# A change to a kernel

A Trainium2 kernel in raw Bass. Each change is traced through the code before it is run; then its result is given, and at the end why.

## The inputs

From the reference program:

~~~python
kernel_name = 'mk_seq_postln_d1_jaxref_r8_8279a6'
~~~

The reference program's inputs, by name, type and shape:

~~~text
L0_attn_hidden_states: float32 [8, 512, 256]
L0_attn_Wq: float32 [256, 256]
L0_attn_Wk: float32 [256, 256]
L0_attn_Wv: float32 [256, 256]
L0_attn_Wo: float32 [256, 256]
L0_attn_Wg1: float32 [8, 256]
L0_attn_Wg2: float32 [256, 8]
L0_attn_o_norm_weight: float32 [8]
L0_ffn_shared_w1: float32 [2, 256, 176]
L0_ffn_shared_b1: float32 [2, 176]
L0_ffn_shared_w2: float32 [2, 176, 256]
L0_ffn_shared_b2: float32 [2, 256]
L0_ffn_routed_w1: float32 [16, 256, 176]
L0_ffn_routed_b1: float32 [16, 176]
L0_ffn_routed_w2: float32 [16, 176, 256]
L0_ffn_routed_b2: float32 [16, 256]
L0_ffn_centroids: float32 [16, 256]
L0_ffn_bias: float32 [16]
~~~

## The kernel

This version passes the check below. Parts that the changes do not touch are left out, as marked.

~~~python
import struct
from contextlib import ExitStack
import concourse.bass as bass
from concourse import mybir
from concourse.alu_op_type import AluOpType as ALU
ACT = mybir.ActivationFunctionType
AX = mybir.AxisListType
F32 = mybir.dt.float32
F16 = mybir.dt.float16
BF16 = mybir.dt.bfloat16
I32 = mybir.dt.int32
P = 128
B, S, D = 8, 512, 256
H, HD = 32, 8
CHUNK, TOPK = 32, 4
NCH = S // CHUNK
NT = S // P
KT = D // P
CPT = P // CHUNK
KORDER = (0, 1, 3, 2)
HG = 4
NG = H // HG
SLOTS = 4
HW = 64
CR = SLOTS * HD
QW = D + D + D + HD
NE, NS, DF, KR = 16, 2, 176, 4
FS, FR = NS * DF, NE * DF
NSH = 3
CHUNKS = [(0, P), (P, P), (2 * P, FS - 2 * P)] + [(FS + P * i, P) for i in range(FR // P)]
NC = len(CHUNKS)
SCALE = HD ** -0.5
BIG = 1e30
PAD = -3e38
CHOSEN = 3e38
TOPW = NCH + 5
UNIT = 2.0 ** 15
OFF = 2.0 ** 15
ROOT = 0x5F3759DF
MOFF = {3: 0, 2: 512, 0: 896, 1: 1024}
POFF = {0: 0, 1: 512, 3: 896, 2: 1024}
SW = 1280
NU = 5
TU = NG * NU
RING = 2
PAIRS = ((0, 1, 0, 1, 0), (2, 1, 0, 2, 1), (0, 1, 2, 0, 1), (2, 0, 1, 2, 1))
BACK = ((2, 2, 2, 2, 2), (3, 3, 3, 3, 3), (3, 2, 4, 3, 3), (3, 3, 3, 3, 2))
C_FIRST, C_TOPK, C_MAX, C_BIAS = (0, 3), (3, 11), (11, 23), (23, 25)
MAX_STEPS = 2
MU = TU // MAX_STEPS
MC = (C_MAX[1] - C_MAX[0]) // MAX_STEPS
DEALT = [(c, part) for c in range(MC) for part in range(7)]
def dealt(u):
    return DEALT[u * len(DEALT) // MU:(u + 1) * len(DEALT) // MU]
C_ID, C_COS, C_SIN, C_AVG, C_BM, C_GM, C_SM, C_ONW, C_RB, C_B1 = 0, 128, 144, 160, 164, 180, 244, 308, 309, 325
C_W = C_B1 + NC
H_ID, H_IND, H_SM, H_RST = 0, 128, 192, 256
H_W = H_RST + H * CPT * (2 + 3 + 4)
G_ID, G_CQ, G_W = 0, 128, 384
ROW_G1 = 64
GRING = 4
R_SEL, R_MAX = CR, CR + NCH
UNITS2 = struct.unpack("f", struct.pack("ee", UNIT, UNIT))[0]
def gate_pieces(c):
    f0 = (c - NSH) * P
    cut = min(P, DF - f0 % DF)
    return [(0, cut, f0 // DF)] + ([(cut, P, f0 // DF + 1)] if cut < P else [])
def gates_landed(m, c):
    g = m * (NC - NSH) + c - NSH
    return sum(len(gate_pieces(NSH + n % (NC - NSH))) for n in range(g % GRING, g + 1, GRING))
GP = 2 * NE + NS
def build(nc, xT_d, x_d, wa_d, wg2_d, wo_d, w1_d, w2_d, cent_d, b2_d, cf_d, ch_d, cg_d, out_d, gates_d, rows_d):
    with ExitStack() as ctx:
        def sb(name, shape, dt=F32):
            return ctx.enter_context(nc.sbuf_tensor(name, shape, dt))
        def sem(name):
            return ctx.enter_context(nc.semaphore(name))
        W1 = sb("W1", [P, 2, KT, FS + FR], F16)
        W2 = sb("W2", [P, 2, NC, D], F16)
        WA = sb("WA", [P, KT, QW])
        WO = sb("WO", [P, KT, D])
        CENT = sb("CENT", [P, 2, KT, NE], F16)
        WG2 = sb("WG2", [P, D])
        CF = sb("CF", [P, C_W])
        CH = sb("CH", [P, H_W], F16)
        CG = sb("CG", [P, G_W], BF16)
        xT = sb("xT", [P, KT, S])
        UK = sb("UK", [P, 6144])
        UQ = sb("UQ", [P, HG * SW])
        EK = UK[:, 0:4096].bitcast(F16).rearrange("p (t h w) -> p t h w", t=NT, h=H)
        rot = UK[:, 4096:6144].rearrange("p (t c) -> p t c", t=NT)
        EQ = UQ[:, 0:4096].bitcast(F16).rearrange("p (t h w) -> p t h w", t=NT, h=H)
        PT = (UK[:, 0:HG * SW].rearrange("p (h w) -> p h w", h=HG),
              UQ[:, :].rearrange("p (h w) -> p h w", h=HG))
        ropeb = sb("ropeb", [P, 2 * D])
        KB = ropeb[:, :].rearrange("p (k d) -> p k d", k=KT)
# ... lines 97 to 100 left out
        eg = qT[:, :, :].rearrange("p k s -> p (k s)").rearrange("p (t d) -> p t d", t=NT)
        gmask = sb("gmask", [P, H, NCH])
        flag = sb("flag", [P, 3, H * NCH], F16)
        negm = flag[:, 0, 0:2 * NT * H].bitcast(F32).rearrange("p (t h) -> p t h", t=NT)
        stage_sel = (flag[:, 1:3, :], gmask[:, :, :].rearrange("p h n -> p (h n)").bitcast(F16).rearrange("p (q s) -> p q s", q=2))
# ... lines 106 to 108 left out
        rep = sb("rep", [P, H, TOPW])
        cbias = sb("cbias", [P, NT, H, NCH], F16)
        qET = sb("qET", [P, H // 2, S], F16)
        qf = qET[:, :, :].rearrange("p a s -> p (a s)").bitcast(F32)
        aT = qf[:, 0:1024].rearrange("p (k s) -> p k s", k=KT)
        kz = sb("kz", [P, H // 2, S], F16)
        CM = sb("CM", [P, H, SW // CHUNK])
        cmf = CM[:, :, :].rearrange("p h c -> p (h c)")
# ... lines 117 to 127 left out
        CENTF = er[:, 0:KT, :]
# ... lines 129 to 134 left out
        GR = sb("GR", [P, S])
# ... lines 136 to 140 left out
        hr = sb("hr", [P, 2, S])
        B2F = hr[0:GP, 0, 0:D]
        hp = sb("hp", [P, 2, 2, S], F16)
        PS = ctx.enter_context(nc.psum_tensor("PS", [P, 8, 512], F32))
        PSH = PS[:, :, :].bitcast(F16)
        BK_H, BK_Y = (4, 5), 6
        BK_PV, BK_OT = 4, 5
        ident = CF[:, C_ID:C_ID + P]
        cos = CF[:, C_COS:C_COS + 16].rearrange("p (t f) -> p t f", t=NT)
        sin = CF[:, C_SIN:C_SIN + 16].rearrange("p (t f) -> p t f", t=NT)
        avg = CF[:, C_AVG:C_AVG + CPT]
        bmask = CF[:, C_BM:C_BM + 16]
        gm_c = CF[:, C_GM:C_GM + 64].rearrange("p (t n) -> p t n", t=NT)
        sm_c = CF[:, C_SM:C_SM + 64].rearrange("p (t n) -> p t n", t=NT)
        onw = CF[:, C_ONW:C_ONW + 1]
        rbias = CF[:, C_RB:C_RB + NE]
        b1 = CF[:, C_B1:C_B1 + NC]
        identh = CH[:, H_ID:H_ID + P]
        ind = CH[:, H_IND:H_IND + 64].rearrange("p (t n) -> p t n", t=NT)
        inner = (None,) + tuple(CH[:, H_RST + o:H_RST + o + H * CPT * n] for o, n in ((0, 2), (H * CPT * 2, 3), (H * CPT * 5, 4)))
        sm_h = CH[:, H_SM:H_SM + 64].rearrange("p (t n) -> p t n", t=NT)
        identb = CG[:, G_ID:G_ID + P]
        causal_q = CG[:, G_CQ:G_CQ + 2 * P]
        s_const = sem("s_const")
        s_small = sem("s_small")
        s_w = [sem(f"s_w{n}") for n in range(4)]
        s_init = sem("s_init")
        s_one = sem("s_one")
        act_w = sem("act_w")
        dve_w = sem("dve_w")
        s_xT = sem("s_xT")
        s_x = sem("s_x")
        s_out = sem("s_out")
        pe_proj = sem("pe_proj")
        dve_rope = sem("dve_rope")
        act_v = sem("act_v")
        act_e = sem("act_e")
# ... lines 178 to 184 left out
        pe_ek = sem("pe_ek")
        act_kz = sem("act_kz")
        pe_eq = sem("pe_eq")
        act_eq = sem("act_eq")
        pe_mx = sem("pe_mx")
        dve_cm = sem("dve_cm")
        dve_sel = sem("dve_sel")
# ... lines 192 to 196 left out
        act_neg = sem("act_neg")
        s_rows = sem("s_rows")
        pe_g1 = sem("pe_g1")
        act_g1 = sem("act_g1")
# ... lines 201 to 236 left out
        def settled_wait(eng, which, count):
            if not isinstance(count, int):
                count = eng.to_reg(count)
                eng.wait_ge(s_one, 1)
            eng.wait_ge(which, count)
        block = ctx.enter_context(nc.Block())
        N_CONST, N_SMALL = 4, 5
        @block.sync
        def _(sp):
            sp.sem_inc(s_out, 16)
            sp.dma_start(xT[:, :, :], xT_d[0:1].rearrange("o (k p) s -> p (o k) s", p=P)).then_inc(s_xT, 16)
            for dst, src in ((WA[:, :, :], wa_d.rearrange("(k p) n -> p k n", p=P)),
                             (CF[:, :], cf_d), (CH[:, :], ch_d), (CG[:, :], cg_d)):
                sp.dma_start(dst, src).then_inc(s_const, 16)
            w1_v = w1_d.rearrange("(k p) n -> k p n", p=P)
            w2_v = w2_d.rearrange("(c p) n -> p c n", p=P)
            k0f = kz[:, :, :].rearrange("p a s -> p (a s)").bitcast(F32)
            sp.dma_start(UK[:, 0:FS + FR], w1_v[0]).then_inc(s_w[0], 16)
            sp.dma_start(UQ[:, 0:FS + FR], w1_v[1]).then_inc(s_w[1], 16)
            for dst, src in ((WG2[0:HD, :], wg2_d), (WG2[ROW_G1:ROW_G1 + HD, :], wg2_d), (B2F, b2_d),
                             (WO[:, :, :], wo_d.rearrange("(k p) n -> p k n", p=P)),
                             (CENTF[:, :, :], cent_d.rearrange("(k p) n -> p k n", p=P))):
                sp.dma_start(dst, src).then_inc(s_small, 16)
            sp.dma_start(qf[:, 0:13 * D].rearrange("p (c n) -> p c n", n=D), w2_v[:, 0:13]).then_inc(s_w[2], 16)
            sp.dma_start(k0f[:, 0:12 * D].rearrange("p (c n) -> p c n", n=D), w2_v[:, 13:NC]).then_inc(s_w[3], 16)
            def load_xT(b):
                sp.dma_start(xT[:, :, :], xT_d[bass.ds(b, 1)].rearrange("o (k p) s -> p (o k) s", p=P)).then_inc(s_xT, 16)
            def load_x(b):
                settled_wait(sp, pool_v, (b + 1) * NG + 1)
                sp.dma_start(x[:, :, :], x_d[bass.ds(b, 1)].rearrange("o (t p) d -> p (o t) d", p=P)).then_inc(s_x, 16)
            def store(b):
                settled_wait(sp, dve_out, (b + 1) * NT)
                sp.dma_start(out_d[bass.ds(b, 1)].rearrange("o (t p) d -> p (o t) d", p=P), x1n[:, :, :]).then_inc(s_out, 16)
            def selection_out(b):
                for n in range(2):
                    sp.wait_ge(act_sel, 2 * b + n + 1)
                    sp.dma_start(rows_d[16 * n:16 * n + 16].rearrange("(q h) n s -> (h n) q s", q=2), stage_sel[n]).then_inc(s_sel, 16)
            def bias_rows(b):
                sp.wait_ge(s_sel, 32 * (b + 1))
                sp.wait_ge(pe_mx, (b + 1) * TU + 1)
                for e in range(2):
                    r = 64 * e + R_SEL
                    sp.dma_start(qET[r:r + NCH, :, :], rows_d.rearrange("(a e) n s -> e n a s", e=2)[e]).then_inc(s_rows, 16)
                sp.wait_ge(act_neg, 2 * (b + 1))
                for e in range(2):
                    r = 64 * e + R_MAX
                    sp.dma_start(qET[r:r + 1, :, :], negT[e::2, :]).then_inc(s_rows, 16)
            def spread_gates(m):
                sp.wait_ge(act_gF, m + 1)
                sp.dma_start(gates_d[m % 2], gF[:, :]).then_inc(s_gd, 16)
                sp.wait_ge(s_gd, 16 * m + 16)
                for c in range(NSH, NC):
                    if m < B - 1 and c == C_MAX[0] + 7:
                        selection_out(m + 1)
                    g = m * (NC - NSH) + c - NSH
                    if g >= GRING:
                        sp.wait_ge(dve_h, g - GRING + 2)
                    for p0, p1, e in gate_pieces(c):
                        sp.dma_start(gB[p0:p1, g % GRING, :], gates_d[m % 2, e:e + 1, :].to_broadcast([p1 - p0, S])
                                     ).then_inc(s_gB[g % GRING], 16)
            sp.wait_ge(pe_g1, 1)
            load_xT(1)
            selection_out(0)
            bias_rows(0)
            load_x(0)
            for b in range(1, B):
                if b < B - 1:
                    sp.wait_ge(pe_g1, b + 1)
                    load_xT(b + 1)
                spread_gates(b - 1)
                bias_rows(b)
                store(b - 1)
                load_x(b)
            spread_gates(B - 1)
            store(B - 1)
            sp.wait_ge(s_out, 16 * B + 16)
        @block.tensor
        def _(pe):
            for credit in (pe_km, pe_gate, pe_mx, pe_oT):
                pe.sem_inc(credit, 1)
            pe.sem_inc(pe_y, 2)
            pe.sem_inc(pe_pv, 2)
            pe.wait_ge(s_const, 16 * N_CONST)
            def project_v(b, j):
                if j == 0:
                    pe.wait_ge(s_xT, 16 * b + 16)
                for k in range(KT):
                    pe.matmul(PS[:, BK_Y + j // 2, (j % 2) * D:(j % 2 + 1) * D], xT[:, k, j * P:(j + 1) * P],
                              WA[:, k, 2 * D:3 * D], start=(k == 0), stop=(k == KT - 1))
            def project_qk(b, j):
                for k in range(KT):
                    mm = pe.matmul(PS[:, j, :], xT[:, k, j * P:(j + 1) * P], WA[:, k, 0:2 * D],
                                   start=(k == 0), stop=(k == KT - 1))
                mm.then_inc(pe_proj, 1)
            def project(b, first, last):
                for j in range(first, last):
                    project_v(b, j)
                    project_qk(b, j)
            def rank_rows(b):
                pe.wait_ge(act_v, 2 * b + 2)
                for k in range(KT):
                    for r, t in ((0, 0), (ROW_G1, D)):
                        mm = pe.matmul(PS[r:r + HD, BK_Y, 0:D], WA[:, k, 3 * D:QW], xT[:, k, t:t + D], start=(k == 0),
                                       stop=(k == KT - 1), tile_position=(0, r))
                mm.then_inc(pe_g1, 1)
            def transpose_q(b, first, last):
                for m in range(KT):
                    for j in range(first, last):
                        mm = pe.transpose(PS[:, m, j * P:(j + 1) * P], rot[:, j, m * P:(m + 1) * P], ident)
                    if last == NT:
                        mm.then_inc(pe_qT, 1)
            def chunk_means(b, first, last):
                for j in range(first, last):
                    for m in range(KT):
                        mm = pe.matmul(PS[:, BK_Y + 1, D + m * NCH + j * CPT:D + m * NCH + (j + 1) * CPT],
                                       rot[:, j, D + m * P:D + (m + 1) * P], avg, start=True, stop=True)
                if last == NT:
                    mm.then_inc(pe_km, 1)
            def chunk_gates(b):
                pe.wait_ge(act_qT, (b + 1) * KT)
                pe.wait_ge(dve_kb, (b + 1) * KT)
                for j, bank in ((1, 3), (2, 0), (3, 1)):
                    for m in range(KT):
                        mm = pe.matmul(PS[:, bank, m * D:(m + 1) * D], qT[:, m, j * P:(j + 1) * P], KB[:, m, :],
                                       start=True, stop=True)
                    mm.then_inc(pe_gate, 1)
            def stack(E, bank, g, done):
                for j in range(NT):
                    for pr in range(2):
                        mm = pe.transpose(PSH[:, bank, pr * S + j * P:pr * S + (j + 1) * P],
                                          E[:, j, bass.ds(g * HG + 2 * pr, 2), :].rearrange("p h w -> p (h w)"), identh)
                mm.then_inc(done, 1)
            def max_unit(g, r, d):
# ... lines 370 to 372 left out
                    tiles = [(pair, 3, 0)]
                elif d < HG:
                    tiles = [(pair, 2, 0), (pair, 0, 3 * P)]
                else:
                    tiles = [(g * 2, 1, 0), (g * 2 + 1, 1, 2 * P)]
                for half in range(2):
                    if d < 2:
                        pe.matmul(PS[:, r + half, 3 * P:4 * P], identb, causal_q[:, 0:P], start=True, stop=False,
                                  skip_group_check=True)
                    elif d < HG:
                        pe.matmul(PS[:, r + half, 2 * P:4 * P], identb, causal_q, start=True, stop=False,
                                  skip_group_check=True)
                    else:
                        pe.matmul(PS[:, r + half, :].rearrange("p (a c) -> p a c", a=2)[:, :, P:2 * P], identb,
                                  causal_q.rearrange("p (a c) -> p a c", a=2), start=True, stop=False,
                                  skip_group_check=True)
                for a, t, o in tiles:
                    for half in range(2):
                        rows, w = slice(64 * half, 64 * half + 64), P * (t + 1)
                        mm = pe.matmul(PS[:, r + half, o:o + w], qET[rows, a, t * P:(t + 1) * P], kz[rows, a, 0:w],
                                       start=False, stop=True, skip_group_check=True, tile_position=(64 * half, 0))
                mm.then_inc(pe_mx, 1)
            def key_unit(g, r, d):
                r = (0, 2, BK_Y)[r]
                pair = g * 2 + d % 2
                if d < 2:
                    tiles = [(pair, 0, 0)]
                elif d < HG:
                    tiles = [(pair, 1, 0), (pair, 3, 3 * P)]
                else:
                    tiles = [(g * 2, 2, 0), (g * 2 + 1, 2, 2 * P)]
                for a, t, o in tiles:
                    for half in range(2):
                        rows, w = slice(64 * half, 64 * half + 64), S - P * t
                        mm = pe.matmul(PS[:, r + half, o:o + w], kz[rows, a, t * P:(t + 1) * P], qET[rows, a, t * P:S],
                                       start=True, stop=True, tile_position=(64 * half, 0))
                mm.then_inc(pe_sc, 1)
            def x1_transpose(m):
                pe.wait_ge(dve_ln, (m + 1) * NT)
                for k in range(KT):
                    for j in range(NT):
                        mm = pe.transpose(PS[:, 4 + k, j * P:(j + 1) * P], x1n[:, j, k * P:(k + 1) * P], ident)
                    mm.then_inc(pe_x1T, 1)
            def router(m):
                pe.wait_ge(dve_z, 2 * m + 1)
                pe.wait_ge(act_x1T, (m + 1) * KT)
                pe.wait_ge(dve_x1T, (m + 1) * KT)
                pe.wait_ge(act_g1, min(m + 2, B) if isinstance(m, int) else m + 2)
                for j in range(NT):
                    for n, (k, a, c) in enumerate((k, a, c) for k in range(KT) for a, c in ((0, 0), (0, 1), (1, 0))):
                        mm = pe.matmul(PS[:, BK_Y, j * NE:(j + 1) * NE], x1T[:, a, k, j * P:(j + 1) * P], CENT[:, c, k, :],
                                       start=(n == 0), stop=(n == 3 * KT - 1))
                mm.then_inc(pe_rt, 1)
            def gate_rows(m):
                settled_wait(pe, dve_g, m + 1)
                for j in range(NT):
                    mm = pe.transpose(PS[0:NE, BK_Y, j * P:(j + 1) * P], gat[:, j, :], ident)
                mm.then_inc(pe_gF, 1)
                for j in range(NT):
                    mm = pe.transpose(PSH[0:GP, BK_Y + 1, j * P:(j + 1) * P], gsp[:, j, :], identh)
                mm.then_inc(pe_gT, 1)
            def open_outputs(m):
                pe.wait_ge(act_gF, m + 1)
                pe.wait_ge(act_gT, m + 1)
                for j in range(NT):
                    for e in range(2):
                        pe.matmul(PS[:, BK_Y + j // 2, (j % 2) * D:(j % 2 + 1) * D], gTp[:, j * P:(j + 1) * P], B2[:, e, :],
                                  start=(j % 2 == 0 and e == 0), stop=False, skip_group_check=True)
            def hidden_cols(c):
                return CHUNKS[c] if isinstance(c, int) else (FS + (c - NSH) * P, P)
            def up(m, c, part):
                f0, w = hidden_cols(c)
                if part == 0:
                    pe.wait_ge(act_h, m * NC + c + 1)
                for n in (2 * part, 2 * part + 1):
                    k, (a, e) = n // 3, ((0, 0), (0, 1), (1, 0))[n % 3]
                    mm = pe.matmul(PS[0:w, BK_H[c % 2], :], W1[:, a, k, bass.ds(f0, w)], x1T[:, e, k, :],
                                   start=(n == 0), stop=(n == 5))
                if part == 2:
                    mm.then_inc(pe_h, 1)
            def down(m, c, slot, j):
                w = hidden_cols(c)[1]
                if j == 0:
                    pe.wait_ge(pool_hp, m * NC + c + 3)
                for a, e in ((0, 0), (0, 1), (1, 0)):
                    last = isinstance(c, int) and c == NC - 1 and (a, e) == (1, 0)
                    mm = pe.matmul(PS[:, BK_Y + j // 2, (j % 2) * D:(j % 2 + 1) * D], hp[0:w, slot, a, j * P:(j + 1) * P],
                                   W2[0:w, e, bass.ds(c, 1), :].rearrange("p o n -> p (o n)"), start=False, stop=last,
                                   skip_group_check=True)
                if j == NT - 1:
                    mm.then_inc(pe_y, 1)
            def turn(b, m, more):
# ... lines 465 to 495 left out
                for i in range(NG // 2):
                    for u in range(2):
# ... lines 498 to 502 left out
                        if u == 0:
                            pe.wait_ge(pool_e, (b + 1) * NT + 1)
                        pe.wait_ge(act_kz, n + 1)
                        stack(EK, 2, i * 2 + u, pe_ek)
                        pe.wait_ge(act_eq, n + 1)
                        stack(EQ, 3, i * 2 + u, pe_eq)
                        if m is not None:
                            for j in range(NT):
# ... lines 511 to 524 left out
                for i in range(MAX_STEPS):
                    for u in range(MU):
                        if u == 1 and i == 0:
                            pe.wait_ge(act_kz, (b + 1) * NG + 1)
                            pe.wait_ge(act_eq, (b + 1) * NG + 1)
                        pe.wait_ge(dve_cm, b * TU + i * MU + u + 1)
                        max_unit(i * (NG // MAX_STEPS) + u // NU, u % RING, u % NU)
                        for cc, part in dealt(u):
                            c = i * MC + C_MAX[0] + cc
                            if i == 0 and part == 0 and cc in (2, 3):
                                pe.wait_ge(act_sel, 2 * b + cc - 1)
                            if m is not None and part < 3:
                                up(m, c, part)
                            elif m is not None:
                                down(m, c - 1, (C_MAX[0] + cc - 1) % 2, part - 3)
                            if i == 0 and part == 2 and cc in (1, 2):
                                selection_rows(c, cc - 1)
                if m is not None:
# ... lines 543 to 546 left out
                    for j in range(NT):
                        down(m, NC - 3, (NC - 3) % 2, j)
                pe.wait_ge(dve_cm, (b + 1) * TU + RING)
                for j in (0, 2, 1, 3):
                    r = ROW_G1 * (j // 2)
                    mm = pe.matmul(PS[:, j // 2, (j % 2) * D:(j % 2 + 1) * D], g1T[r:r + HD, (j % 2) * P:(j % 2 + 1) * P],
                                   WG2[r:r + HD, :], start=True, stop=True, tile_position=(r, 0))
                    if j % 2:
                        mm.then_inc(pe_g, 1)
                for j in range(NT):
                    pe.wait_ge(dve_bias, b * NT + j + 1)
                    mm = pe.transpose(PS[0:H, 2 + j // 3, j * P:(j + 1) * P], negm[:, j, :], ident)
                    if j >= 2:
                        mm.then_inc(pe_neg, 1)
                def late_down(c):
                    for j in range(NT):
                        down(m, c, c % 2, j)
                if m is not None:
                    late_down(NC - 2)
                    late_down(NC - 1)
                pe.wait_ge(s_rows, 64 * (b + 1))
                pe.wait_ge(act_eg, 2 * b + 2)
                def unit(g, gs, d):
                    pe.wait_ge(act_p, b * TU + g * NU + d + 1 + RING - BACK[gs][d])
                    if gs == 1 and d == 0 and m is not None:
                        pe.wait_ge(dve_z, 2 * m + 3)
                    key_unit(g, PAIRS[gs][d], d)
                def outputs(g, gs, n):
                    t = KORDER[n]
                    pe.wait_ge(pool_p, (b * NG + g) * NT + n + 1)
                    if n == 0:
                        pe.wait_ge(pool_v, b * NG + g + 1 + 1)
                        pe.wait_ge(dve_o, b * NG + g + 1)
                    o, w = POFF[t], S - P * t
                    for hh in range(HG):
                        mm = pe.matmul(PS[32 * hh:32 * hh + HD + 1, BK_PV, t * P:S], vst[:, gs % 2, t, hh, :], PT[gs % 2][:, hh, o:o + w],
                                       start=(n == 0), stop=(n == NT - 1), skip_group_check=True, tile_position=(0, 32 * hh))
                    if n == NT - 1:
                        mm.then_inc(pe_pv, 1)
                def to_tokens(g):
                    n = b * NG + g
                    pe.wait_ge(dve_o, n + 1 + 1)
                    pe.wait_ge(dve_otok, n + 1)
                    for j in range(NT):
                        mm = pe.transpose(PS[:, BK_OT, j * P:(j + 1) * P], osb[:, j * P:(j + 1) * P], ident)
                    mm.then_inc(pe_oT, 1)
                def group(g, gs):
                    for d in range(3):
                        unit(g, gs, d)
                    if gs > 1:
                        to_tokens(g - 2)
                    for t in range(NT):
                        outputs(g - 1, gs - 1, t)
                        if t + 3 < NU:
                            unit(g, gs, t + 3)
                for d in range(NU):
                    unit(0, 0, d)
                group(1, 1)
                for i in range(NG // 2 - 1):
                    for u in range(2):
                        group(i * 2 + 2 + u, 2 + u)
                if more:
                    pe.wait_ge(act_p, (b + 1) * TU + RING - 1)
                    project_v(b + 1, 0)
                to_tokens(NG - 2)
                for t in range(NT):
                    outputs(NG - 1, NG - 1, t)
                if more:
                    pe.wait_ge(act_p, (b + 1) * TU + RING)
                    project_qk(b + 1, 0)
                to_tokens(NG - 1)
                if more:
                    project(b + 1, 1, NT - 1)
                pe.wait_ge(dve_on, (b + 1) * (NG // 2))
# ... lines 621 to 653 left out
        def _(act):
            for credit in (act_kz, act_eq):
                act.sem_inc(credit, 1)
            act.sem_inc(act_h, 2)
# ... lines 658 to 662 left out
            def high_w2(n):
                c0, c1 = ((0, 13), (13, NC))[n]
                act.wait_ge(s_w[n + 2], 16)
                src = qf if n == 0 else kz[:, :, :].rearrange("p a s -> p (a s)").bitcast(F32)
                nc.scalar.activation(W2[:, 0, c0:c1, :].rearrange("p c n -> p (c n)"), src[:, 0:(c1 - c0) * D],
                                     ACT.Copy).then_inc(act_w, 1)
            def relu(m, c, slot):
                w = CHUNKS[c][1] if isinstance(c, int) else P
                act.wait_ge(pe_h, m * NC + c + 1)
                act.wait_ge(pool_hp, m * NC + c + 1)
                bias = b1[0:w, c:c + 1] if isinstance(c, int) else b1[:, bass.ds(c, 1)]
                nc.scalar.activation(hr[0:w, slot, :], PS[0:w, BK_H[c % 2], :], ACT.Relu, bias=bias).then_inc(act_h, 1)
            def high(m, c, slot):
                w = CHUNKS[c][1] if isinstance(c, int) else P
                if isinstance(c, int) and c < NSH:
                    act.wait_ge(act_h, m * NC + c + 3)
                else:
                    act.wait_ge(dve_h, m * (NC - NSH) + c - NSH + 2)
                act.wait_ge(pe_y, m * NC + c + 1)
                nc.scalar.activation(hp[0:w, slot, 0, :], hr[0:w, slot, :], ACT.Copy).then_inc(s_high, 1)
            def chunks(m, first, last):
                for c in range(first, last):
                    relu(m, c, c % 2)
                    high(m, c, c % 2)
            def x1T_parts(m):
                for k in range(KT):
                    act.wait_ge(pe_x1T, m * KT + k + 1)
                    if k == 0:
                        act.wait_ge(pe_y, m * NC + 2)
                    nc.scalar.activation(x1T[:, 0, k, :], PS[:, 4 + k, :], ACT.Copy).then_inc(act_x1T, 1)
            def route(m):
                act.wait_ge(pe_rt, m + 1)
                nc.scalar.activation(er[:, :, :].rearrange("p t e -> p (t e)"), PS[:, BK_Y, 0:NT * NE], ACT.Exp,
                                     scale=-1.0).then_inc(act_rt, 1)
            def gate_rows(m):
                act.wait_ge(pe_gF, m + 1)
                if m > 0:
                    act.wait_ge(s_gd, 16 * m)
                nc.scalar.activation(gF[:, :], PS[0:NE, BK_Y, :], ACT.Copy).then_inc(act_gF, 1)
                act.wait_ge(pe_gT, m + 1)
                nc.scalar.activation(gTp, PSH[0:GP, BK_Y + 1, 0:S], ACT.Copy).then_inc(act_gT, 1)
            def stack_high(b, first, last):
                for j in range(first, last):
                    act.wait_ge(dve_rope, b * NT + j + 1)
                    if j == 0:
                        act.wait_ge(pe_pv, b * NG + 2)
                    for E, c0, s0, step in ((EQ, 0, 0, 1), (EK, D, 0, 2)):
                        src = rot[:, j, c0:c0 + D].rearrange("p (h d) -> p h d", h=H).unsqueeze(2).to_broadcast([P, H, 2, HD])
                        dst = E[:, j, :, 0:CR].rearrange("p h (s d) -> p h s d", s=SLOTS)[:, :, s0:s0 + step + 1:step, :]
                        nc.scalar.activation(dst, src, ACT.Copy).then_inc(act_e, 1)
            def copy_v(b):
                for i in range(2):
                    act.wait_ge(pe_proj, b * NT + 2 * i + 2)
                    if i == 0:
                        act.wait_ge(dve_x1, 2 * b + 1)
                    nc.scalar.activation(v[:, 2 * i:2 * i + 2, :].rearrange("p t d -> p (t d)"), PS[:, BK_Y + i, :],
                                         ACT.Copy).then_inc(act_v, 1)
            def turn(b, m, more):
# ... lines 721 to 736 left out
                for i in range(0, NG // 2):
                    for u in range(2):
# ... lines 739 to 743 left out
                        nc.scalar.activation(kz[:, bass.ds(i * 4 + u * 2, 2), :],
                                             PSH[:, 2, :].rearrange("p (a s) -> p a s", a=2), ACT.Copy).then_inc(act_kz, 1)
                        act.wait_ge(pe_eq, n + 1)
                        nc.scalar.activation(qET[:, bass.ds(i * 4 + u * 2, 2), :],
                                             PSH[:, 3, :].rearrange("p (a s) -> p a s", a=2), ACT.Copy).then_inc(act_eq, 1)
                        if m is not None:
                            high(m, c, (C_TOPK[0] + u) % 2)
# ... lines 751 to 761 left out
                def output_gate(i):
                    act.wait_ge(pe_g, 2 * b + i + 1)
                    nc.scalar.activation(eg[:, 2 * i:2 * i + 2, :].rearrange("p t d -> p (t d)"), PS[:, i, :], ACT.Tanh,
                                         scale=0.5).then_inc(act_eg, 1)
                def maxima(n):
                    act.wait_ge(pe_neg, 2 * b + n + 1)
                    s0, s1 = ((0, 3 * P), (3 * P, S))[n]
                    nc.scalar.activation(negT[:, s0:s1], PS[0:H, 2 + n, s0:s1], ACT.Copy, scale=1.0 / UNIT).then_inc(act_neg, 1)
                if m is not None:
                    relu(m, NC - 2, NC % 2)
# ... lines 772 to 779 left out
                def probabilities(g, gs):
                    for d in range(NU):
                        act.wait_ge(pe_sc, b * TU + g * NU + d + 1)
                        if d == 0:
                            act.wait_ge(pe_pv, b * NG + g + 1)
# ... lines 785 to 822 left out
            for c in range(NSH, NC):
                relu(m, c, c % 2)
        @block.gpsimd
        def _(pool):
            for credit in (pool_v, pool_e):
                pool.sem_inc(credit, 1)
            pool.sem_inc(pool_hp, 2)
            zero = pool.to_reg(0.0)
            nc.gpsimd.memset(hp[:, :, :, :], 0.0).then_inc(s_one, 1)
            nc.gpsimd.memset(vst[:, :, :, :, HD:HD + 1], 1.0).then_inc(s_init, 1)
            pool.drain()
            pool.wait_ge(dve_w, 2)
            def low(m, c, slot):
                w = CHUNKS[c][1] if isinstance(c, int) else P
                pool.wait_ge(s_high, m * NC + c + 1)
                nc.gpsimd.tensor_tensor(hp[0:w, slot, 1, :], hr[0:w, slot, :], hp[0:w, slot, 0, :],
                                        ALU.subtract).then_inc(pool_hp, 1)
            def turn(b, m):
                settled_wait(pool, pe_pv, b * NG + 2)
                nc.gpsimd.memset(EQ[:, :, :, CR:HW].bitcast(F32), 0.0)
                nc.gpsimd.memset(EK[:, :, :, R_MAX:HW].bitcast(F32), UNITS2)
                for j in range(NT):
                    nc.gpsimd.tensor_scalar(EK[:, j, :, CR:CR + NCH], ind[:, j:j + 1, :].to_broadcast([P, H, NCH]),
                                            1.0, 0.0, ALU.mult, ALU.add)
                    for n, (E, c0, hi, lo, step) in enumerate(((EQ, 0, 0, 2, 1), (EK, D, 0, 1, 2))):
                        pool.wait_ge(act_e, (b * NT + j) * 2 + n + 1)
                        src = rot[:, j, c0:c0 + D].rearrange("p (h d) -> p h d", h=H).unsqueeze(2).to_broadcast([P, H, 2, HD])
                        e4 = E[:, j, :, 0:CR].rearrange("p h (s d) -> p h s d", s=SLOTS)
                        ins = nc.gpsimd.tensor_tensor(e4[:, :, lo:lo + step + 1:step, :], src,
                                                      e4[:, :, hi:hi + step + 1:step, :], ALU.subtract)
                    ins.then_inc(pool_e, 1)
                if m is not None:
                    for c in range(*C_FIRST):
                        low(m, c, c % 2)
                    for (first, last), steps in ((C_TOPK, NG // 2), (C_MAX, MAX_STEPS)):
                        n = (last - first) // steps
                        pool.drain()
                        for i in range(0, steps):
                            for u in range(n):
                                low(m, i * n + first + u, (first + u) % 2)
                    for c in range(*C_BIAS):
                        low(m, c, c % 2)
                def stage(g, gs):
                    settled_wait(pool, pe_pv, b * NG + g + 1)
                    vg = v[:, :, bass.ds(g * HG * HD, HG * HD)].rearrange("p t (h d) -> p t h d", h=HG)
                    ones = vst[:, gs % 2, :, :, HD:HD + 1].to_broadcast([P, NT, HG, HD])
                    nc.gpsimd.tensor_tensor(vst[:, gs % 2, :, :, 0:HD], vg, ones, ALU.mult).then_inc(pool_v, 1)
                def causal(g, gs):
                    for n, t in enumerate(KORDER):
                        if n != 2:
                            settled_wait(pool, act_p, b * TU + g * NU + (2, HG, HG, NU)[n] + RING)
                        block = PT[gs % 2][:, :, POFF[t]:POFF[t] + P]
                        nc.gpsimd.affine_select(block, block, [[0, HG], [1, P]], ALU.is_ge, zero, base=0,
                                                channel_multiplier=-1).then_inc(pool_p, 1)
                settled_wait(pool, act_v, (b + 1) * 2)
                stage(0, 0)
                for i in range(0, NG // 2 - 1):
                    for u in range(2):
                        causal(i * 2 + u, u)
                        stage(i * 2 + u + 1, u + 1)
                causal(NG - 2, 0)
                stage(NG - 1, 1)
                causal(NG - 1, 1)
# ... lines 886 to 892 left out
        def _(dve):
# ... lines 894 to 900 left out
            nc.vector.memset(sc[:, :, NE:TOPW], PAD)
            nc.vector.tensor_tensor(rep[:, :, 0:NCH], gm_c[:, 0:1, :].to_broadcast([P, H, NCH]),
                                    sm_c[:, 0:1, :].to_broadcast([P, H, NCH]), ALU.max)
            dve.drain()
            nc.vector.tensor_scalar(cbias[:, 0], rep[:, :, 0:NCH], -OFF, None, ALU.max).then_inc(s_init, 1)
            def low_w2(n):
                c0, c1 = ((0, 13), (13, NC))[n]
                dve.wait_ge(act_w, n + 3)
                src = qf if n == 0 else kz[:, :, :].rearrange("p a s -> p (a s)").bitcast(F32)
                nc.vector.tensor_tensor(W2[:, 1, c0:c1, :].rearrange("p c n -> p (c n)"), src[:, 0:(c1 - c0) * D],
                                        W2[:, 0, c0:c1, :].rearrange("p c n -> p (c n)"), ALU.subtract).then_inc(dve_w, 1)
            def link(ins):
                dve.drain()
                return ins
            def gated(m, c, slot, split=False):
                r = (m * (NC - NSH) + c - NSH) % GRING
                dve.wait_ge(s_gB[r], 16 * gates_landed(m, c))
                dve.wait_ge(act_h, m * NC + c + 3)
                nc.vector.tensor_tensor(hr[:, slot, :], hr[:, slot, :], gB[:, r, :], ALU.mult).then_inc(dve_h, 1)
                if split:
                    dve.drain()
                    dve.wait_ge(pe_y, m * NC + c + 1)
                    nc.vector.tensor_copy(hp[:, slot, 0, :], hr[:, slot, :]).then_inc(s_high, 1)
            def root_guess(n):
                a, y, t = ms[:, 0:n], ry[:, 0:n], rt[:, 0:n]
                link(nc.vector.tensor_scalar(t.bitcast(I32), a.bitcast(I32), 1, None, ALU.logical_shift_right))
                link(nc.vector.tensor_scalar(y.bitcast(I32), t.bitcast(I32), -1.0, float(ROOT), ALU.mult, ALU.add))
            def newton(n, steps):
                a, y, t = ms[:, 0:n], ry[:, 0:n], rt[:, 0:n]
                for _ in range(steps):
                    link(nc.vector.tensor_tensor(t, y, y, ALU.mult))
                    link(nc.vector.scalar_tensor_tensor(out=t, in0=t, scalar=-0.5, in1=a, op0=ALU.mult, op1=ALU.mult))
                    link(nc.vector.scalar_tensor_tensor(out=y, in0=t, scalar=1.5, in1=y, op0=ALU.add, op1=ALU.mult))
            def layernorm(src, dst, done):
# ... lines 935 to 943 left out
                for j in range(NT):
                    nc.vector.tensor_scalar(dst[:, j, :], src[:, j, :], mv[:, j, 0:1], ry[:, j:j + 1],
                                            ALU.subtract, ALU.mult).then_inc(done, 1)
            def x1T_parts(m):
                for k in range(KT):
                    dve.wait_ge(act_x1T, m * KT + k + 1)
                    nc.vector.tensor_tensor(x1T[:, 1, k, :], PS[:, 4 + k, :], x1T[:, 0, k, :], ALU.subtract).then_inc(dve_x1T, 1)
# ... lines 951 to 972 left out
            def finish(m):
                dve.wait_ge(pe_y, (m + 1) * NC + 2)
                for i in range(2):
                    xs = x1n[:, 2 * i:2 * i + 2, :].rearrange("p t d -> p (t d)")
                    nc.vector.scalar_tensor_tensor(out=xs, in0=xs, scalar=2.0, in1=PS[:, BK_Y + i, :],
                                                   op0=ALU.mult, op1=ALU.add).then_inc(dve_z, 1)
                dve.drain()
                layernorm(x1n, x1n, dve_out)
                dve.drain()
            def rope(b, first, last):
                for j in range(first, last):
# ... lines 984 to 991 left out
                    nc.vector.tensor_tensor(o[:, :, 0, :], o[:, :, 0, :], w[:, :, 1, :], ALU.subtract)
                    nc.vector.tensor_tensor(o[:, :, 1, :], o[:, :, 1, :], w[:, :, 0, :], ALU.add).then_inc(dve_rope, 1)
                    dve.drain()
            def block_diagonal(b):
                dve.wait_ge(pe_km, b + 1 + 1)
                for k in range(KT):
                    nc.vector.tensor_tensor(
                        KB[:, k, :].rearrange("p (h n) -> p h n", n=NCH),
                        PS[:, BK_Y + 1, D + k * NCH:D + (k + 1) * NCH].unsqueeze(1).to_broadcast([P, 16, NCH]),
                        bmask.unsqueeze(2).to_broadcast([P, 16, NCH]), ALU.mult).then_inc(dve_kb, 1)
            def best(b, j, bank, part):
                w = CPT * (j + 1)
                if part == 0:
                    dve.wait_ge(pe_gate, b * 3 + j + 1)
                    nc.vector.tensor_tensor(gmask[:, :, 0:w], PS[:, bank, :].rearrange("p (h n) -> p h n", n=NCH)[:, :, 0:w],
                                            gm_c[:, j:j + 1, 0:w].to_broadcast([P, H, w]), ALU.add).then_inc(dve_gm, 1)
                    dve.drain()
                for h in range(part * H // 2, (part + 1) * H // 2):
                    nc.vector.max(top8[:, h, :], gmask[:, h, 0:w])
# ... lines 1011 to 1033 left out
            def turn(b, m, more):
# ... lines 1035 to 1040 left out
                else:
# ... lines 1042 to 1046 left out
                    nc.vector.tensor_tensor(B2[:, 1, :], B2F, B2[:, 0, :], ALU.subtract).then_inc(dve_w, 1)
                    nc.vector.tensor_scalar(WO[:, :, :], WO[:, :, :], onw, None, ALU.mult).then_inc(dve_w, 1)
                waiting = iter(range(*C_TOPK) if m is not None else ())
                def gate_next():
                    for c in waiting:
                        gated(m, c, c % 2)
                        break
# ... lines 1054 to 1067 left out
                for i in range(0, MAX_STEPS):
                    for u in range(MU):
                        dve.wait_ge(pe_mx, b * TU + i * MU + u + 1 + 1)
                        h0, d = (i * (NG // MAX_STEPS) + u // NU) * HG, u % NU
                        src = PS[:, 2 * (u % RING):2 * (u % RING) + 2, :].rearrange("p e (c k) -> p e c k", k=CHUNK)
# ... lines 1073 to 1092 left out
                def copy_outputs(g):
                    dve.wait_ge(pe_pv, b * NG + g + 1 + 2)
                    nc.vector.tensor_copy(osb[:, :], PS[:, BK_PV, :]).then_inc(dve_o, 1)
                def keep(g, u):
                    dve.wait_ge(pe_oT, b * NG + g + 1 + 1)
                    nc.vector.tensor_copy(otok[:, :, u * HG:(u + 1) * HG, :],
                                          PS[:, BK_OT, :].rearrange("p (t h d) -> p t h d", t=NT, h=HG)[:, :, :, 0:HD + 1]
                                          ).then_inc(dve_otok, 1)
                def two_groups(i, last):
# ... lines 1102 to 1123 left out
                    link(nc.vector.scalar_tensor_tensor(out=eg_4, in0=eg_4, scalar=1.0, in1=sq,
                                                        op0=ALU.add, op1=ALU.mult).then_inc(dve_on, 1))
                copy_outputs(0)
                dve.wait_ge(act_eg, b * 2 + 2)
# ... lines 1128 to 1135 left out
                for i in range(2):
                    dve.wait_ge(pe_att, 2 * b + i + 1)
                    nc.vector.tensor_tensor(x1n[:, 2 * i:2 * i + 2, :].rearrange("p t d -> p (t d)"), PS[:, 4 + i, :],
                                            x[:, 2 * i:2 * i + 2, :].rearrange("p t d -> p (t d)"), ALU.add).then_inc(dve_x1, 1)
                dve.drain()
                layernorm(x1n, x1n, dve_ln)
# ... lines 1142 to 1155 left out
def kernel(**inputs):
    import numpy as np
    import ml_dtypes
    import concourse.bacc as bacc
    from concourse.bass_utils import run_bass_kernel_spmd as run
    a = {k[3:]: np.asarray(val) for k, val in inputs.items()}
    f32 = np.float32
    x = np.ascontiguousarray(a["attn_hidden_states"])
    cf = np.zeros((P, C_W), f32)
    p = np.arange(P)
    cf[:, C_ID:C_ID + P] = np.eye(P, dtype=f32)
    inv_freq = f32(1.0) / np.power(f32(10000.0), np.arange(0, HD, 2, dtype=f32) / f32(HD))
    freqs = np.arange(S, dtype=f32)[:, None] * inv_freq[None, :].astype(f32)
    tab = lambda t: t.astype(f32).reshape(NT, P, HD // 2).transpose(1, 0, 2).reshape(P, -1)
    cf[:, C_COS:C_COS + 16] = tab(np.cos(freqs))
    cf[:, C_SIN:C_SIN + 16] = tab(np.sin(freqs))
    cf[:, C_AVG:C_AVG + CPT] = (p[:, None] // CHUNK == np.arange(CPT)) / f32(CHUNK)
    cf[:, C_BM:C_BM + 16] = p[:, None] // HD == np.arange(16)
    own = (np.arange(NT)[None, :, None] * CPT + p[:, None, None] // CHUNK)
    n = np.arange(NCH)[None, None, :]
    cf[:, C_GM:C_GM + 64] = np.where(n < own, 0.0, -BIG).reshape(P, -1)
    cf[:, C_SM:C_SM + 64] = np.where(n == own, 0.0, -OFF).reshape(P, -1)
    ch = np.zeros((P, H_W), np.float16)
    ch[:, H_ID:H_ID + P] = np.eye(P)
    ch[:, H_IND:H_IND + 64] = np.where(n == own, UNIT, 0.0).reshape(P, -1)
    ch[:, H_RST:] = np.concatenate([np.tile(np.arange(w) != 0, H) for w in (2 * CPT, 3 * CPT, 4 * CPT)])
    ch[:, H_SM:H_SM + 64] = np.where(n == own, 0.0, -OFF).reshape(P, -1)
    cg = np.zeros((P, G_W), f32)
    cg[:, G_ID:G_ID + P] = np.eye(P)
    cg[:, G_CQ:G_CQ + 2 * P] = np.tile(np.where(p[None, :] > p[:, None], -BIG, 0.0), 2)
    cf[:, C_ONW] = np.tile(a["attn_o_norm_weight"], P // HD)
    cf[:, C_RB:C_RB + NE] = a["ffn_bias"][None, :]
    b1 = np.concatenate([a["ffn_shared_b1"].reshape(-1), a["ffn_routed_b1"].reshape(-1)])
    w2f = np.concatenate([a["ffn_shared_w2"].reshape(-1, D), a["ffn_routed_w2"].reshape(-1, D)])
    w2 = np.zeros((NC * P, D), f32)
    for c, (f0, m) in enumerate(CHUNKS):
        cf[0:m, C_B1 + c] = b1[f0:f0 + m]
        w2[c * P:c * P + m] = w2f[f0:f0 + m]
    cols = lambda w: w.transpose(1, 0, 2).reshape(D, -1)
    arrays = {
        "in_xT": x.transpose(0, 2, 1),
        "in_x": x,
        "in_wa": np.concatenate([a["attn_Wq"].T, a["attn_Wk"].T, a["attn_Wv"].T, a["attn_Wg1"].T], axis=1),
        "in_wg2": a["attn_Wg2"].T,
        "in_wo": a["attn_Wo"].T,
        "in_w1": np.concatenate([cols(a["ffn_shared_w1"]), cols(a["ffn_routed_w1"])], axis=1),
        "in_w2": w2,
        "in_cent": a["ffn_centroids"].T,
        "in_b2": np.concatenate([a["ffn_routed_b2"], a["ffn_routed_b2"], a["ffn_shared_b2"]]),
        "in_cf": cf,
        "in_ch": ch,
        "in_cg": cg.astype(ml_dtypes.bfloat16),
    }
    arrays = {key: np.ascontiguousarray(val) for key, val in arrays.items()}
    nc = bacc.Bacc("TRN2", target_bir_lowering=False, num_devices=1)
    args = [nc.dram_tensor(key, val.shape, mybir.dt.from_np(val.dtype), kind="ExternalInput").ap()
            for key, val in arrays.items()]
    args.append(nc.dram_tensor("out", (B, S, D), F32, kind="ExternalOutput").ap())
    args.append(nc.dram_tensor("gates", (2, NE, S), F32, kind="Internal").ap())
    args.append(nc.dram_tensor("rows", (H, NCH, S), F16, kind="Internal").ap())
    build(nc, *args)
    return run(nc, [arrays], core_ids=[0]).results[0]["out"]
~~~

## The check

Each version is built for the chip and then run in the instruction-level simulator with its race detector on. The run must end, and the outputs must be finite and agree with the reference within bounds. A version can fail by a data race, a semaphore race, a deadlock, NaN or inf, wrong values, a read of memory that it has not written, or a refusal by the build. The simulator fills memory that was never written with NaN and refuses most reads of bytes that still belong to an earlier tile. The race detector takes semaphore waits and drains, with what follows from them, as order. Queue order serves between TensorE's matmuls and transposes, except in the row-tile case below; on another engine it does not order a compute instruction's write after an earlier compute instruction's read, whatever the distance. It also counts as data races, when nothing orders them, two engines on one PSUM bank and 32-partition quadrant, reads included; two matmuls from different row tiles of one tiling mode into one bank and quadrant; and two Pool instructions in which different Q7 cores both read or both write the same 16 partitions, the cores being counted from each operand's start partition. A wait on an engine's compute instruction covers its earlier compute instructions. Most reads of SBUF or PSUM bytes last written under another tensor's name are refused, padding included.

## Change 1, to the kernel above

~~~diff
--- before.py
+++ after.py
@@ -1,4 +1,3 @@
-import struct
 from contextlib import ExitStack
 import concourse.bass as bass
 from concourse import mybir
@@ -60,7 +59,6 @@
 ROW_G1 = 64
 GRING = 4
 R_SEL, R_MAX = CR, CR + NCH
-UNITS2 = struct.unpack("f", struct.pack("ee", UNIT, UNIT))[0]
 def gate_pieces(c):
     f0 = (c - NSH) * P
     cut = min(P, DF - f0 % DF)
@@ -69,7 +67,7 @@
     g = m * (NC - NSH) + c - NSH
     return sum(len(gate_pieces(NSH + n % (NC - NSH))) for n in range(g % GRING, g + 1, GRING))
 GP = 2 * NE + NS
-def build(nc, xT_d, x_d, wa_d, wg2_d, wo_d, w1_d, w2_d, cent_d, b2_d, cf_d, ch_d, cg_d, out_d, gates_d, rows_d):
+def build(nc, xT_d, x_d, wa_d, wg2_d, wo_d, w1_d, w2_d, cent_d, b2_d, cf_d, ch_d, cg_d, kr_d, out_d, gates_d, rows_d):
     with ExitStack() as ctx:
         def sb(name, shape, dt=F32):
             return ctx.enter_context(nc.sbuf_tensor(name, shape, dt))
@@ -156,7 +154,6 @@
         rbias = CF[:, C_RB:C_RB + NE]
         b1 = CF[:, C_B1:C_B1 + NC]
         identh = CH[:, H_ID:H_ID + P]
-        ind = CH[:, H_IND:H_IND + 64].rearrange("p (t n) -> p t n", t=NT)
         inner = (None,) + tuple(CH[:, H_RST + o:H_RST + o + H * CPT * n] for o, n in ((0, 2), (H * CPT * 2, 3), (H * CPT * 5, 4)))
         sm_h = CH[:, H_SM:H_SM + 64].rearrange("p (t n) -> p t n", t=NT)
         identb = CG[:, G_ID:G_ID + P]
@@ -271,12 +268,17 @@
                 for n in range(2):
                     sp.wait_ge(act_sel, 2 * b + n + 1)
                     sp.dma_start(rows_d[16 * n:16 * n + 16].rearrange("(q h) n s -> (h n) q s", q=2), stage_sel[n]).then_inc(s_sel, 16)
-            def bias_rows(b):
+            def selection_in(b):
+                sp.wait_ge(act_kz, (b + 1) * NG + 1)
+                for e in range(2):
+                    r = 64 * e + R_SEL
+                    sp.dma_start(kz[r:r + NCH + 1, :, :], kr_d).then_inc(s_rows, 16)
+                sp.wait_ge(act_eq, (b + 1) * NG + 1)
                 sp.wait_ge(s_sel, 32 * (b + 1))
-                sp.wait_ge(pe_mx, (b + 1) * TU + 1)
                 for e in range(2):
                     r = 64 * e + R_SEL
                     sp.dma_start(qET[r:r + NCH, :, :], rows_d.rearrange("(a e) n s -> e n a s", e=2)[e]).then_inc(s_rows, 16)
+            def maximum_in(b):
                 sp.wait_ge(act_neg, 2 * (b + 1))
                 for e in range(2):
                     r = 64 * e + R_MAX
@@ -288,6 +290,8 @@
                 for c in range(NSH, NC):
                     if m < B - 1 and c == C_MAX[0] + 7:
                         selection_out(m + 1)
+                    if m < B - 1 and c == C_MAX[0] + 9:
+                        selection_in(m + 1)
                     g = m * (NC - NSH) + c - NSH
                     if g >= GRING:
                         sp.wait_ge(dve_h, g - GRING + 2)
@@ -297,14 +301,15 @@
             sp.wait_ge(pe_g1, 1)
             load_xT(1)
             selection_out(0)
-            bias_rows(0)
+            selection_in(0)
+            maximum_in(0)
             load_x(0)
             for b in range(1, B):
                 if b < B - 1:
                     sp.wait_ge(pe_g1, b + 1)
                     load_xT(b + 1)
                 spread_gates(b - 1)
-                bias_rows(b)
+                maximum_in(b)
                 store(b - 1)
                 load_x(b)
             spread_gates(B - 1)
@@ -388,7 +393,7 @@
                                   skip_group_check=True)
                 for a, t, o in tiles:
                     for half in range(2):
-                        rows, w = slice(64 * half, 64 * half + 64), P * (t + 1)
+                        rows, w = slice(64 * half, 64 * half + R_SEL), P * (t + 1)
                         mm = pe.matmul(PS[:, r + half, o:o + w], qET[rows, a, t * P:(t + 1) * P], kz[rows, a, 0:w],
                                        start=False, stop=True, skip_group_check=True, tile_position=(64 * half, 0))
                 mm.then_inc(pe_mx, 1)
@@ -403,7 +408,7 @@
                     tiles = [(g * 2, 2, 0), (g * 2 + 1, 2, 2 * P)]
                 for a, t, o in tiles:
                     for half in range(2):
-                        rows, w = slice(64 * half, 64 * half + 64), S - P * t
+                        rows, w = slice(64 * half, 64 * half + R_MAX + 1), S - P * t
                         mm = pe.matmul(PS[:, r + half, o:o + w], kz[rows, a, t * P:(t + 1) * P], qET[rows, a, t * P:S],
                                        start=True, stop=True, tile_position=(64 * half, 0))
                 mm.then_inc(pe_sc, 1)
@@ -563,8 +568,7 @@
                         down(m, c, c % 2, j)
                 if m is not None:
                     late_down(NC - 2)
-                    late_down(NC - 1)
-                pe.wait_ge(s_rows, 64 * (b + 1))
+                pe.wait_ge(s_rows, 96 * (b + 1))
                 pe.wait_ge(act_eg, 2 * b + 2)
                 def unit(g, gs, d):
                     pe.wait_ge(act_p, b * TU + g * NU + d + 1 + RING - BACK[gs][d])
@@ -599,7 +603,11 @@
                         outputs(g - 1, gs - 1, t)
                         if t + 3 < NU:
                             unit(g, gs, t + 3)
-                for d in range(NU):
+                for d in range(2):
+                    unit(0, 0, d)
+                if m is not None:
+                    late_down(NC - 1)
+                for d in range(2, NU):
                     unit(0, 0, d)
                 group(1, 1)
                 for i in range(NG // 2 - 1):
@@ -840,10 +848,8 @@
             def turn(b, m):
                 settled_wait(pool, pe_pv, b * NG + 2)
                 nc.gpsimd.memset(EQ[:, :, :, CR:HW].bitcast(F32), 0.0)
-                nc.gpsimd.memset(EK[:, :, :, R_MAX:HW].bitcast(F32), UNITS2)
-                for j in range(NT):
-                    nc.gpsimd.tensor_scalar(EK[:, j, :, CR:CR + NCH], ind[:, j:j + 1, :].to_broadcast([P, H, NCH]),
-                                            1.0, 0.0, ALU.mult, ALU.add)
+                nc.gpsimd.memset(EK[:, :, :, CR:HW].bitcast(F32), 0.0)
+                for j in range(NT):
                     for n, (E, c0, hi, lo, step) in enumerate(((EQ, 0, 0, 2, 1), (EK, D, 0, 1, 2))):
                         pool.wait_ge(act_e, (b * NT + j) * 2 + n + 1)
                         src = rot[:, j, c0:c0 + D].rearrange("p (h d) -> p h d", h=H).unsqueeze(2).to_broadcast([P, H, 2, HD])
@@ -1205,6 +1211,8 @@
         "in_cf": cf,
         "in_ch": ch,
         "in_cg": cg.astype(ml_dtypes.bfloat16),
+        "in_kr": np.broadcast_to(np.concatenate([np.where(np.arange(S)[None, :] // CHUNK == np.arange(NCH)[:, None], UNIT, 0.0),
+                                                 np.full((1, S), UNIT)])[:, None, :], (NCH + 1, H // 2, S)).astype(np.float16),
     }
     arrays = {key: np.ascontiguousarray(val) for key, val in arrays.items()}
     nc = bacc.Bacc("TRN2", target_bir_lowering=False, num_devices=1)
~~~

### Trace

1. The hunks in order.
- `UNITS2`, `import struct` and the alias `ind` are removed.
- `build` takes `kr_d`.
- `bias_rows` becomes `selection_in` (kz rows from `kr_d`, qET selection rows from `rows_d`) and `maximum_in` (negT rows). The `pe_mx` wait goes; waits on `act_kz` and `act_eq` come.
- `spread_gates` calls `selection_in(m + 1)` at c == C_MAX[0] + 9. The outer SP loop calls `maximum_in`.
- `max_unit` contracts R_SEL rows per half. `key_unit` contracts R_MAX + 1 rows.
- The PE wait on `s_rows` goes from 64 to 96 per batch. `late_down(NC - 1)` moves behind `unit(0,0,0)` and `unit(0,0,1)`.
- Pool zeroes EK from CR to HW and drops the `ind` copies.
- The host adds `in_kr`.

2. Numbers: CR = 4*8 = 32, NCH = 16, R_SEL = 32, R_MAX = 48, HW = 64, NG = 8, TU = 40, FS = 352, FR = 2816, NC = 3 + 22 = 25. `max_unit` reads partitions 0-31 and 64-95. `key_unit` reads 0-48 and 64-112.

3. Host and arguments. `arrays` ends in_cf, in_ch, in_cg, in_kr, then out, gates, rows. The signature ends `cf_d, ch_d, cg_d, kr_d, out_d, gates_d, rows_d`, so they match. `in_kr` concatenates (16,512) and (1,512), broadcast to (17,16,512) fp16. The destination `kz[r:r + NCH + 1, :, :]` is [17,16,512] fp16: the shape is equal, and the dtype is equal too, so there is no cast, which a DMA from SP could not do. UNIT = 32768 fits fp16. With 17 partitions the outer dims allow k = 1, but the completion increment still totals 16, and the contiguous rows give far fewer than 65,535 descriptors.

4. Are the values the same? Before, kz row 32+n held UNIT where key s lies in chunk n (`ind` transposed), and rows 48-63 held UNIT. Now row 32+n is `np.arange(S) // CHUNK == n`, and row 48 is UNIT. Rows 49-63 of qET are zero from the EQ memset, so dropping them from the contraction changes nothing. For `max_unit`, qET rows 32-63 were zero when it ran, so contracting 32 rows gives the same sum.

5. Does every key row read have a writer? Rows 0-31 come through the transposes. kz rows 32-48 and 96-112 come from the first two DMAs, qET rows 32-47 and 96-111 from the next two, and rows 48 and 112 from negT. That is six DMAs, 96 per batch, and PE waits `96 * (b + 1)`. Batch 0 needs 96, batch 3 needs 384, batch 7 needs 768. Increments of batch b+1 cannot fill in: `selection_in(b+1)` first needs `act_kz` of batch b+1, whose stacks PE issues after this wait. The value is thus the full total, with no ambiguous meeting.

6. Is the kz DMA ordered after the Act writes? `act_kz` has one credit plus 8 per batch; the wait `(b + 1) * NG + 1` is 9 for b=0, 65 for b=7, the entire count each time. `act_eq` is alike. Earlier `key_unit` reads are covered: PE matmuls complete in order, the stacks follow them, `pe_ek` releases Act, and Act's copy precedes the wait. The next batch's Act overwrite follows PE's `s_rows` wait in the same way. The kz staging of w2 is older than the first Act copy, so `selection_in(0)` adds no new hazard there.

7. Removed `pe_mx` wait: can a max unit still read rows the DMA writes? DMA writes 32-48 and 96-112; the reads are `slice(64 * half, 64 * half + R_SEL)`, 0-31 and 64-95. These are disjoint partitions in both kz and qET. That slice closes it. `maximum_in` needs `act_neg`, which covers negT; SP has already waited on `act_eq`.

8. rows_d: `selection_out(b+1)` rewrites it after `act_sel` of batch b+1, which sits behind PE's wait on the `s_rows` total of batch b, which contains the read of rows_d. Within a batch, `s_sel >= 32*(b+1)` precedes the read. Both orders hold.

9. Can SP stall? For m=0, at c=18 `selection_out(1)` waits `act_sel` 4. Those selection rows follow the PE line `pe.wait_ge(act_kz, (b + 1) * NG + 1)` at u == 1, i == 0, apart from the exact body of `selection_rows`, which is left out. So at c=20 the kz and eq counts have already arrived or come without needing gates of chunk 20. Only `s_sel` remains, a DMA already issued. m=6 runs it for b=7; m=7 skips it. Batch 0 calls it directly.

10. The moved `late_down(24)`: PE now waits for `s_rows` and `act_eg` before it. Does either depend on down(24)? `maximum_in(b)` follows `spread_gates(b-1)`; its last wait is on `dve_h` for chunk 20. It precedes `store(b - 1)`, the call that needs finish. `high(24)` waits `pe_y >= m*25 + 25`, which with two credits means down(22), issued earlier. `relu(24)` waits pool_hp for low(22). `act_eg` needs `pe_g`, already issued. The printed consumer of down(24) is `finish`, waiting `(m+1)*NC + 2`; its place in DVE's turn is left out, but the earlier `dve_bias` waits were met before `late_down(24)` in the old order too.

11. Units 0 and 1 wait `act_p` at b*40+1 and b*40+2, within the RING credit. Their banks are 0,1 and 2,3. Bank 0,1 gate reads are covered by `act_eg`; bank 2,3 negm reads by `act_neg`, then SP, then `s_rows`. Down(24) uses banks 6 and 7, first taken by `unit(1,1,0)`, which waits `dve_z 2m+3`. Unit 2 waits b*40+3, needing probabilities of unit 0, whose `pe_sc` is already issued. Down(24) itself waits `pool_hp` for low(24), not for a probability in the printed lines. Bank 4, read by relu(24), is first written by outputs after down(24). `start=True` in banks 0-3 clears no bits in banks 6 or 7.

12. Row tiling: K=32 at (0,0) and (64,0) is a 32-row tile, the form the g1T matmuls use with 8 rows. Half 0 goes to bank r, half 1 to r+1. The remap of r in `max_unit` is left out, but DVE reads banks 2*(u % RING) and the next. g1T puts row tile 0 in bank 0 and 64 in bank 1, so no bank mixes row tiles of this mode, and `dve_cm` lies between. K=49 still spans a 64-row tile starting at 0 or 64.

13. Pool: `EK[:, :, :, CR:HW].bitcast(F32)` has 32 halves, 16 words, even start. It is disjoint from columns 0:CR written by Act and by the subtract, and `pool_e` on the later instruction covers it before PE's stack. The removed `tensor_scalar` carried no wait. With it went the overwrite of CR:48, so stack transposes finite zeros there.

14. Forecast: no fault appears in the printed lines. The riskiest new access is the DMA into kz and qET while max units still run; the R_SEL slice, together with the `act_kz` and `act_eq` waits, closes it. Residual doubt lies in left-out turn bodies around the moved down. A pass is expected.

Verdict before the run: it passes the check (chance of passing: 87 in 100).

### Result

The version passed the check. It also gave the right result on a Trainium2 chip.

## Why change 1 passed

A near version produced NaN or inf:

~~~text
NonfiniteError: PS has 406 nan elements, 0.30975341796875%
~~~

From that version to this one:

~~~diff
--- before.py
+++ after.py
@@ -848,7 +848,6 @@
             def turn(b, m):
                 settled_wait(pool, pe_pv, b * NG + 2)
-                if b == 0:
-                    nc.gpsimd.memset(EQ[:, :, :, CR:HW].bitcast(F32), 0.0)
-                    nc.gpsimd.memset(EK[:, :, :, CR:HW].bitcast(F32), 0.0)
+                nc.gpsimd.memset(EQ[:, :, :, CR:HW].bitcast(F32), 0.0)
+                nc.gpsimd.memset(EK[:, :, :, CR:HW].bitcast(F32), 0.0)
                 for j in range(NT):
                     for n, (E, c0, hi, lo, step) in enumerate(((EQ, 0, 0, 2, 1), (EK, D, 0, 1, 2))):
~~~

The easiest place to break is the padding of EQ and EK, columns `CR:HW`, 32 to 63. `max_unit` no longer reads those rows, and of them `key_unit` reads only rows 32 to 48, which six DMAs per batch replace in kz and qET. The zeros look needless, yet `stack` still transposes all 64 columns of each head into PSUM banks 2 and 3.

EQ and EK are views of UQ and UK columns 0 to 4095. The same buffers are `PT`, F32 probabilities over columns 0 to 5119, so each batch overwrites the padding. Pool's `turn` rewrites it every batch, after `settled_wait(pool, pe_pv, b * NG + 2)`: `nc.gpsimd.memset(EK[:, :, :, CR:HW].bitcast(F32), 0.0)` and its EQ twin. `pool_e` then releases the stacks.

The near version put both memsets under `if b == 0:`. From the second batch on, the padding held halves of F32 probabilities read as F16, some of them likely NaN patterns, and the run stopped with "PS has 406 nan elements". The message names PS but not the instruction; the stack transposes are the likely writers. The deciding rule comes from the code's aliasing together with the message: bytes that another view has overwritten with data that may be NaN patterns in the dtype read, as halves of F32 are in F16, must for this check be given finite values again before a full-width transpose whose whole output in PSUM is then read in that dtype. The version also ran correctly on the chip; the near version on a chip is not run.

The trace in hindsight. The forecast was right. Steps 5, 7 and 13 decided it: 96 row increments per batch, disjoint partitions for max reads and DMA writes, and zeros in `CR:HW` before the stacks. Step 13 reached "stack transposes finite zeros there" but never named the reuse of UK and UQ as `PT`, the reason the memsets must run every batch. Steps 8, 9 and 10 rest partly on left-out turn bodies, and step 12 on the left-out remap in `max_unit`; the pass settles their doubts about a stall or race in this build.

To carry over. When a change narrows which padded rows later matmuls read, check whether an earlier full-width transpose still carries the padding through PSUM, and whether the buffer's other views overwrite it each iteration so that its clearing must repeat.
